# Rework of the kernel tail: the last two tiles' layer-0 products, their PSUM evacuation and their output stores

A Trainium2 kernel in raw Bass, reviewed for correctness before it was run.

## The reference

~~~python
import numpy as np
import jax
import jax.numpy as jnp
def _softmax(x, axis=-1):
    return jax.nn.softmax(x, axis=axis)
def _gelu(x):
    return jax.nn.gelu(x, approximate=True)
def _silu(x):
    return jax.nn.silu(x)
def _sigmoid(x):
    return jax.nn.sigmoid(x)
def _layernorm(x, axis=-1, eps=1e-05):
    m = jnp.mean(x, axis=axis, keepdims=True)
    v = jnp.var(x, axis=axis, keepdims=True)
    return (x - m) / jnp.sqrt(v + eps)
def _scatter_add(tgt, idx, src, axis=0):
    return tgt.at[idx].add(src)
def _segment_sum(src, seg, n):
    return jax.ops.segment_sum(src, seg, n)
kernel_name = 'mk_cond_resid_d2_seqx_r4_1a746b'
def setup_inputs(seed: int=0):
    np.random.seed(seed)
    _w = jnp.asarray
    def _rec_inputs():
        import jax
        import jax.numpy as jnp
        _rk = jax.random.key(seed)
        x = -7.109e-05 + 0.9999 * jax.random.normal(jax.random.fold_in(_rk, 1), (32, 64, 512), jnp.float32)
        _lenS = 64 - jax.random.randint(jax.random.fold_in(_rk, 7), (32,), 0, max(1, 64 // 4) + 1, jnp.int32)
        _lenS2 = 64 - jax.random.randint(jax.random.fold_in(_rk, 8), (32,), 0, max(1, 64 // 4) + 1, jnp.int32)
        itok_B_1_198 = jax.random.randint(jax.random.fold_in(_rk, 11), (32,), 1, 199, jnp.int32)
        itok_B_0_6 = jax.random.randint(jax.random.fold_in(_rk, 12), (32,), 0, 7, jnp.int32)
        return (x, itok_B_1_198, itok_B_0_6)
    x, itok_B_1_198, itok_B_0_6 = _rec_inputs()
    def _L0_cond_setup():
        import jax, jax.numpy as jnp
        import numpy as np
        B, C, T = (128, 64, 512)
        S, D = (200, 64)
        key = jax.random.key(seed)
        k1, k2, k3 = jax.random.split(key, 3)
        x = jax.random.normal(k1, (B, C, T), dtype=jnp.float32)
        conditions = jax.random.randint(k2, (B,), 0, S, dtype=jnp.int64)
        weights = jax.random.normal(k3, (S, C, D), dtype=jnp.float32) / jnp.sqrt(jnp.float32(C))
        return {'x': x, 'conditions': conditions, 'weights': weights}
    _L0_cond_all = _L0_cond_setup()
    _L0_cond_in = {k: v for k, v in _L0_cond_all.items() if k in ('weights',)}
    del _L0_cond_all
    def _L1_cond_setup():
        import jax, jax.numpy as jnp
        import numpy as np
        B, T, D_IN, D_OUT = (16, 512, 512, 512)
        N_ADAPTERS, RANK = (8, 16)
        key = jax.random.key(seed)
        k_x, k_w, k_a, k_b, k_s, k_idx = jax.random.split(key, 6)
        x = jax.random.normal(k_x, (B, T, D_IN), dtype=jnp.float32)
        W = jax.random.normal(k_w, (D_OUT, D_IN), dtype=jnp.float32) * (1.0 / np.sqrt(D_IN))
        A = jax.random.normal(k_a, (N_ADAPTERS, RANK, D_IN), dtype=jnp.float32) * 0.02
        Bm = jax.random.normal(k_b, (N_ADAPTERS, D_OUT, RANK), dtype=jnp.float32) * 0.02
        scalings = jnp.ones((N_ADAPTERS,), dtype=jnp.float32)
        adapter_idx = jax.random.randint(k_idx, (B,), 0, N_ADAPTERS, dtype=jnp.int32)
        return {'x': x, 'W': W, 'A': A, 'Bm': Bm, 'scalings': scalings, 'adapter_idx': adapter_idx}
    _L1_cond_all = _L1_cond_setup()
    _L1_cond_in = {k: v for k, v in _L1_cond_all.items() if k in ('W', 'A', 'Bm', 'scalings')}
    del _L1_cond_all
    return {'x': x, 'itok_B_1_198': itok_B_1_198, 'itok_B_0_6': itok_B_0_6, 'L0_cond_weights': _L0_cond_in['weights'], 'L1_cond_W': _L1_cond_in['W'], 'L1_cond_A': _L1_cond_in['A'], 'L1_cond_Bm': _L1_cond_in['Bm'], 'L1_cond_scalings': _L1_cond_in['scalings']}
def reference(x, itok_B_1_198, itok_B_0_6, L0_cond_weights, L1_cond_W, L1_cond_A, L1_cond_Bm, L1_cond_scalings):
    import jax
    import jax.numpy as jnp
    def _L0_cond_ref(x, conditions, weights):
        import jax, jax.numpy as jnp
        import numpy as np
        B, C, T = (128, 64, 512)
        S, D = (200, 64)
        w = weights[conditions]
        return jnp.einsum('bct,bcd->bdt', x, w)
    def _L1_cond_ref(x, W, A, Bm, scalings, adapter_idx):
        import jax, jax.numpy as jnp
        import numpy as np
        B, T, D_IN, D_OUT = (16, 512, 512, 512)
        N_ADAPTERS, RANK = (8, 16)
        H = jnp.einsum('btd,od->bto', x, W)
        A_b = A[adapter_idx]
        B_b = Bm[adapter_idx]
        s_b = scalings[adapter_idx]
        xa = jnp.einsum('btd,brd->btr', x, A_b)
        delta = jnp.einsum('btr,bor->bto', xa, B_b)
        delta = jax.lax.stop_gradient(delta * s_b[:, None, None])
        return H + delta
    x = x + _L0_cond_ref(x, itok_B_1_198, L0_cond_weights)
    x = x + _L1_cond_ref(x, L1_cond_W, L1_cond_A, L1_cond_Bm, L1_cond_scalings, itok_B_0_6)
    return x
_drawn_inputs = setup_inputs
def setup_inputs(seed=0):
    import zlib
    import numpy as np
    out = dict(_drawn_inputs(seed))
    spreads = {'L1_cond_scalings': (1.0, 0.2)}
    factors = {}
    for name, (base, spread) in spreads.items():
        noise = np.random.default_rng([zlib.crc32(name.encode()), seed]).standard_normal(out[name].shape)
        drawn = base * np.exp(spread * noise) if base else spread * noise
        out[name] = jnp.asarray(drawn.astype(out[name].dtype))
    for name, factor in factors.items():
        out[name] = (out[name] * factor).astype(out[name].dtype)
    return out
~~~

## The kernel before

This version passed the check below.

~~~python
from contextlib import ExitStack
import concourse.bass as bass
from concourse import mybir
def adapted_residual_kernel(nc, xt, heads, w0, head_a, head_b, head_c, head_d, w_late_t, a_t, b_t, out):
    fp32 = mybir.dt.float32
    fp32r = mybir.dt.float32r
    int32 = mybir.dt.int32
    ALU = mybir.AluOpType
    ACT = mybir.ActivationFunctionType
    ds = bass.ds
    EARLY = 3
    P, WIDTH = xt.shape[1:]
    TILES = xt.shape[0] + EARLY
    C = w0.shape[1]
    PER = P // C
    K = WIDTH // P
    ADAPTERS, RANK, OUT = b_t.shape
    AC = PER * RANK
    ROW = AC + OUT + AC
    HALF = (OUT + AC) // 2
    LATE = OUT - HALF
    BANK = 512
    GROUPS = 4
    XBUFS = 3
    BBUFS = 4
    WARM_UP = 8
    READ = 2
    LOW_V, LOW_B, LOW_U = 1, 2, 3
    PLAIN = 2
    AHEAD = 6
    FIRST = (AC, 0)
    A_BANK = (1, 0)
    A_AT = BANK - HALF
    Z_PARTS = (((BANK - HALF, 0, HALF), (0, HALF, OUT - HALF)),
               ((BANK - HALF + AC, 0, HALF - AC), (0, HALF - AC, HALF)))
    BANK_AT = (BANK - HALF, 0)
    RAW_A = (AC + LATE, 0)
    HH, HL, LH = 0, 1, 2
    PRODUCTS = [(n, k) for n in (HH, LH, HL) for k in range(K)]
    ROWS = (K - 1, *range(K // 2, K - 1), *range(0, K // 2))
    LOWER, UPPER = (0, K // 2), (K // 2, K)
    HEADS = (head_a, head_b, head_c, head_d)
    HEAD_AT = [sum(h.shape[1] for h in HEADS[:i]) for i in range(len(HEADS) + 1)]
    X_HALF = K // 2 * P
    W_AT = (HEAD_AT[0] + X_HALF, HEAD_AT[2])
    X_AT = ((HEAD_AT[0], HEAD_AT[2] + 2 * HALF), (HEAD_AT[1] + HALF, HEAD_AT[3]),
            (HEAD_AT[3] + X_HALF, HEAD_AT[3] + 2 * X_HALF))
    PIECES = (((0, HALF), LOWER), ((0, HALF), UPPER), ((HALF, OUT), UPPER), ((HALF, OUT), LOWER))
    DIAGONAL = ((1, 2 * P, HALF), (2, 0, P), (3, P, 2 * P), (1, HALF, 3 * P), (0, 3 * P, 4 * P))
    ADDED = (1, 3, 0, 5)
    BATCHES = ((0, 1), (1, 2)) + tuple((t, t + 2) for t in range(2, TILES, 2))
    BATCH_OF = [next(i for i, (a, b) in enumerate(BATCHES) if a <= t < b) for t in range(TILES)]
    ctx = ExitStack()
    with ctx:
        def sb(name, shape, dt):
            return ctx.enter_context(nc.sbuf_tensor(name, shape, dt))
        def ps(name, shape):
            return ctx.enter_context(nc.psum_tensor(name, shape, fp32))
        def sem(name):
            return ctx.enter_context(nc.semaphore(name))
        index_sb = sb("index_sb", [1, 2 * TILES * PER], int32)
        ident = sb("ident", [P, P], fp32)
        own_rank = sb("own_rank", [P, PER, RANK], fp32)
        group_sb = sb("group_sb", [P, GROUPS], fp32)
        warmed = sb("warmed", [1, 1], fp32)
        head = sb("head", [P, HEAD_AT[-1]], fp32)
        w_late = sb("w_late", [P, K, AC + LATE + AC], fp32)
        moving = sb("moving", [P, 2, K, ROW], fp32r)
        a_scales = sb("a_scales", [P, ADAPTERS * K * RANK + ADAPTERS], fp32)
        a_scaled = sb("a_scaled", [P, ADAPTERS, K * RANK], fp32)
        a_table = sb("a_table", [P, ADAPTERS, 2, K * RANK], fp32r)
        b_raw = sb("b_raw", [P, BBUFS, OUT], fp32)
        b_high = sb("b_high", [P, 2, OUT], fp32r)
        b_stack = sb("b_stack", [P, 2, OUT], fp32r)
        x_raw = sb("x_raw", [P, TILES - EARLY, WIDTH], fp32)
        x_high = sb("x_high", [P, XBUFS, WIDTH], fp32r)
        x_low = sb("x_low", [P, XBUFS, WIDTH], fp32r)
        w0_sb = sb("w0_sb", [P, TILES, P], fp32)
        w0_parts = sb("w0_parts", [P, TILES, 2, P], fp32r)
        low_rank = sb("low_rank", [P, 2, PER, RANK, GROUPS], fp32)
        own_low_rank = sb("own_low_rank", [P, PER, RANK], fp32)
        low_rank_parts = sb("low_rank_parts", [P, 2, PER, RANK, GROUPS], fp32r)
        v_high = sb("v_high", [P, 2, P], fp32r)
        v_rest = sb("v_rest", [P, P], fp32)
        v_stack = sb("v_stack", [P, 2, P], fp32r)
        z_high = sb("z_high", [P, 2, OUT], fp32r)
        z_low = sb("z_low", [P, 2, OUT], fp32r)
        z_plain = sb("z_plain", [P, PLAIN, OUT], fp32)
        out_sb = sb("out_sb", [P, TILES, OUT], fp32)
        z_ps = [ps(f"z_ps{i}", [P, 2, BANK]) for i in range(2)]
        out_ps = [ps(f"out_ps{i}", [P, OUT]) for i in range(2)]
        v_ps = [ps(f"v_ps{i}", [P, BANK]) for i in range(2)]
        index_loaded = sem("index_loaded")
        head_loaded = [sem(f"head_loaded{i}") for i in range(len(HEADS))]
        w_late_loaded = sem("w_late_loaded")
        x_loaded = [head_loaded[3]] + [sem(f"x_loaded{t}") for t in range(EARLY, TILES)]
        a_loaded = sem("a_loaded")
        b_loaded = [sem(f"b_loaded{i}") for i in range(BBUFS)]
        w0_loaded = [sem(f"w0_loaded{i}") for i in range(len(BATCHES))]
        ident_step = sem("ident_step")
        ident_ready = sem("ident_ready")
        own_rank_ready = sem("own_rank_ready")
        w0_cleared = sem("w0_cleared")
        w_diag = sem("w_diag")
        w_high_ready = sem("w_high_ready")
        w_low_ready = sem("w_low_ready")
        a_scaled_ready = sem("a_scaled_ready")
        a_high_ready = sem("a_high_ready")
        a_ready = sem("a_ready")
        raw_cols_ready = sem("raw_cols_ready")
        a_cols_ready = sem("a_cols_ready")
        b_high_ready = sem("b_high_ready")
        groups_ready = sem("groups_ready")
        b_stack_ready = sem("b_stack_ready")
        x_high_ready = sem("x_high_ready")
        x_low_ready = sem("x_low_ready")
        w0_added = sem("w0_added")
        w0_high_ready = sem("w0_high_ready")
        w0_low_ready = sem("w0_low_ready")
        a_bank_done = sem("a_bank_done")
        w_bank_done = sem("w_bank_done")
        plain_bank_done = [sem(f"plain_bank_done{t}") for t in range(PLAIN)]
        plain_rank_ready = [sem(f"plain_rank_ready{t}") for t in range(PLAIN)]
        low_rank_ready = sem("low_rank_ready")
        rank_high_ready = sem("rank_high_ready")
        rank_parts_ready = sem("rank_parts_ready")
        v_rest_ready = sem("v_rest_ready")
        v_done = sem("v_done")
        v_high_ready = sem("v_high_ready")
        v_ready = sem("v_ready")
        z_plain_ready = [sem(f"z_plain_ready{t}") for t in range(PLAIN)]
        z_high_ready = [sem("z_high_a_ready"), sem("z_high_w_ready")]
        z_low_ready = [sem("z_low_a_ready"), sem("z_low_w_ready")]
        out_done = sem("out_done")
        out_ready = sem("out_ready")
        last_done = sem("last_done")
        last_ready = sem("last_ready")
        stored = sem("stored")
        a_raw = a_scales[:, 0:ADAPTERS * K * RANK].rearrange("p (a n) -> p a n", a=ADAPTERS)
        scale_sb = a_scales[:, ADAPTERS * K * RANK:]
        A_PART, W_PART = 0, 1
        def x_block(t, k):
            at = X_AT[t][k // (K // 2)] + k % (K // 2) * P
            return head[:, at:at + P]
        def x_of(t):
            return head[:, X_AT[t][0]:X_AT[t][0] + WIDTH] if t < EARLY else x_raw[:, t - EARLY, :]
        def w_rows(p):
            (c0, _), (k0, k1) = PIECES[p]
            if c0:
                return w_late[:, k0:k1, AC:AC + LATE]
            return head[:, W_AT[p]:W_AT[p] + 2 * HALF].rearrange("p (k n) -> p k n", k=K // 2)
        def w_block(k, c0, c1):
            if c0 >= HALF:
                return w_late[:, k, AC + c0 - HALF:AC + c1 - HALF]
            at = W_AT[k // (K // 2)] + k % (K // 2) * HALF
            return head[:, at + c0:at + c1]
        block = ctx.enter_context(nc.Block())
        def read_indices(eng, kind, t, count, tiles):
            _, values = nc.values_load_multi_w_load_instructions(
                index_sb[0:1, PER * (TILES * kind + t):PER * (TILES * kind + t + tiles)], engines=(eng.engine,), min_val=0, max_val=count - 1)
            return [values[PER * i:PER * (i + 1)] for i in range(tiles)]
        def side(t):
            return 0 if t < PLAIN else t % 2
        def bank_of(t, part):
            return A_BANK[side(t)] if part == A_PART else 1 - A_BANK[side(t)]
        def z_part(t, part):
            bank = bank_of(t, part)
            at, col, n = Z_PARTS[side(t)][bank]
            if t < PLAIN and part == A_PART and RAW_A[t] == 0:
                at += AC
            return z_ps[t % 2][:, bank, at:at + n], col, n
        @block.sync
        def _(sync):
            def load_x(t):
                sync.dma_start(x_raw[:, t - EARLY, :], xt[t - EARLY]).then_inc(x_loaded[t - 2], 16)
            def load_w0(which, t):
                for s in range(PER):
                    sync.dma_start(w0_sb[s * C:(s + 1) * C, t, s * C:(s + 1) * C],
                                   w0[ds(which[s], 1), :, :].rearrange("a c d -> (a c) d"),
                                   ).then_inc(w0_loaded[BATCH_OF[t]], 16)
            def store(t):
                sync.wait_ge(out_ready, t + 1)
                sync.dma_start(out[PER * t:PER * (t + 1), :, :].rearrange("s c l -> (s c) l"),
                               out_sb[:, t, :]).then_inc(stored, 16)
            sync.dma_start(index_sb[:], heads.rearrange("(a n) -> a n", a=1)).then_inc(index_loaded, 16)
            sync.dma_start(head[:, HEAD_AT[1]:HEAD_AT[2]], head_b).then_inc(head_loaded[1], 16)
            sync.dma_start(head[:, HEAD_AT[3]:HEAD_AT[4]], head_d).then_inc(head_loaded[3], 16)
            sync.dma_start(w_late[:, :, AC:AC + LATE], w_late_t).then_inc(w_late_loaded, 16)
            sync.wait_ge(index_loaded, 16)
            which = read_indices(sync, 0, 0, w0.shape[0], 2 * READ)
            sync.wait_ge(w0_cleared, 1)
            load_w0(which[0], 0)
            load_w0(which[1], 1)
            load_x(3)
            load_w0(which[2], 2)
            load_w0(which[3], 3)
            for t in range(4, TILES):
                if t % READ == 0:
                    which = read_indices(sync, 0, t, w0.shape[0], READ)
                load_x(t)
                load_w0(which[t % READ], t)
                if t >= AHEAD:
                    store(t - AHEAD)
            for t in range(TILES - AHEAD, TILES - 1):
                store(t)
            last = TILES - 1
            _, col, n = z_part(last, W_PART)
            sync.wait_ge(last_ready, 1)
            sync.dma_start(out[PER * last:, :, col:col + n].rearrange("s c l -> (s c) l"),
                           out_sb[:, last, col:col + n]).then_inc(stored, 16)
        @block.gpsimd
        def _(pool):
            nc.gpsimd.memset(ident[:], 0.0).then_inc(ident_step, 1)
            pool.wait_ge(ident_step, 1)
            nc.gpsimd.affine_select(out=ident[:], in_=ident[:], compare_op=ALU.not_equal, fill=1.0,
                                    base=0, pattern=[[-1, P]], channel_multiplier=1).then_inc(ident_ready, 1)
            def take_a(which, t):
                at = 0 if t % 2 else AC + OUT
                if t >= PLAIN + 2:
                    pool.wait_ge(a_bank_done, t - 1 - PLAIN)
                for s in range(PER):
                    dst = moving[:, :, :, at + s * RANK:at + (s + 1) * RANK].rearrange("p h k r -> p (h k) r")
                    src = a_table[:, ds(which[s], 1), :, :].rearrange("p a h (k r) -> p (a h k) r", k=K)
                    nc.gpsimd.tensor_copy(dst, src.bitcast(fp32)).then_inc(a_cols_ready, 1)
            def load_b(which, t):
                if t >= BBUFS:
                    pool.wait_ge(b_stack_ready, t - BBUFS + 1)
                for s in range(PER):
                    pool.dma_start(b_raw[s * C:(s + 1) * C, t % BBUFS, :],
                                   b_t[ds(which[s], 1), :, :].rearrange("a r (g n) -> (a r) g n", g=1)
                                   .to_broadcast([RANK, GROUPS, OUT]),
                                   ).then_inc(b_loaded[t % BBUFS], 16)
            def add_identity(i):
                first, end = BATCHES[i]
                pool.wait_ge(w0_loaded[i], 16 * PER * (end - first))
                every = ident[:].rearrange("p (a q) -> p a q", a=1).to_broadcast([P, end - first, P])
                nc.gpsimd.tensor_tensor(out=w0_sb[:, first:end, :], in0=w0_sb[:, first:end, :], in1=every,
                                        op=ALU.add).then_inc(w0_added, 1)
            nc.gpsimd.memset(w0_sb[:], 0.0).then_inc(w0_cleared, 1)
            pool.wait_ge(ident_ready, 1)
            pool.wait_ge(index_loaded, 16)
            which = read_indices(pool, 1, 0, ADAPTERS, 2 * READ)
            pool.wait_ge(a_loaded, 16)
            load_b(which[0], 0)
            load_b(which[1], 1)
            add_identity(0)
            add_identity(1)
            load_b(which[2], 2)
            pool.wait_ge(a_ready, 1)
            take_a(which[2], 2)
            load_b(which[3], 3)
            add_identity(BATCH_OF[3])
            take_a(which[3], 3)
            for t in range(4, TILES):
                if t % READ == 0:
                    which = read_indices(pool, 1, t, ADAPTERS, READ)
                else:
                    add_identity(BATCH_OF[t])
                load_b(which[t % READ], t)
                take_a(which[t % READ], t)
        @block.scalar
        def _(act):
            act.dma_start(head[:, HEAD_AT[0]:HEAD_AT[1]], head_a).then_inc(head_loaded[0], 16)
            act.dma_start(head[:, HEAD_AT[2]:HEAD_AT[3]], head_c).then_inc(head_loaded[2], 16)
            act.dma_start(a_scales[:], a_t).then_inc(a_loaded, 16)
            nc.scalar.activation(warmed[:], nc.const_aps.tensor(1.0, [1, 1], fp32), ACT.Copy)
            act.wait_ge(index_loaded, 16)
            first = read_indices(act, 1, 0, ADAPTERS, PLAIN)
            def high_of_w(p):
                (c0, c1), (k0, k1) = PIECES[p]
                if p < 2:
                    act.wait_ge(head_loaded[0], 16)
                    act.wait_ge(head_loaded[p + 1], 16)
                else:
                    act.wait_ge(w_late_loaded, 16)
                if ADDED[p]:
                    act.wait_ge(w_diag, ADDED[p])
                nc.scalar.activation(moving[:, 0, k0:k1, AC + c0:AC + c1], w_rows(p),
                                     ACT.Copy).then_inc(w_high_ready, 1)
            def take_raw_a(t):
                at = RAW_A[t]
                for s in range(PER):
                    dst = w_late[:, :, at + s * RANK:at + (s + 1) * RANK]
                    src = a_raw[:, ds(first[t][s], 1), :].rearrange("p a (k r) -> p (a k) r", k=K)
                    nc.scalar.activation(dst, src, ACT.Copy,
                                         scale=scale_sb[:, ds(first[t][s], 1)]).then_inc(raw_cols_ready, 1)
            def high_of_z(t, part):
                z, col, n = z_part(t, part)
                if part == A_PART:
                    act.wait_ge(low_rank_ready, t - PLAIN + 1)
                else:
                    act.wait_ge(w_bank_done, t + 1)
                if t >= PLAIN + 2:
                    act.wait_ge(out_done, t - 1)
                nc.scalar.activation(z_high[:, t % 2, col:col + n], z, ACT.Copy).then_inc(z_high_ready[part], 1)
            def take_z(t, part):
                z, col, n = z_part(t, part)
                if part == A_PART:
                    act.wait_ge(plain_rank_ready[t], 1)
                else:
                    act.wait_ge(w_bank_done, t + 1)
                nc.scalar.activation(z_plain[:, t, col:col + n], z, ACT.Copy).then_inc(z_plain_ready[t], 1)
            def high_of_b(t):
                act.wait_ge(b_loaded[t % BBUFS], 16 * PER * (t // BBUFS + 1))
                if t >= 2:
                    act.wait_ge(b_stack_ready, t - 1)
                nc.scalar.activation(b_high[:, t % 2, :], b_raw[:, t % BBUFS, :], ACT.Copy,
                                     scale=group_sb[:, LOW_B:LOW_B + 1]).then_inc(b_high_ready, 1)
            def high_of_x(t):
                act.wait_ge(x_loaded[t - 2], 16)
                if t >= PLAIN + XBUFS:
                    act.wait_ge(w_bank_done, t - XBUFS + 1)
                nc.scalar.activation(x_high[:, t % XBUFS, :], x_of(t), ACT.Copy).then_inc(x_high_ready, 1)
            def high_of_v(t):
                act.wait_ge(v_done, t + 1)
                if t >= 2:
                    act.wait_ge(v_ready, t - 1)
                nc.scalar.activation(v_high[:, t % 2, :], v_ps[t % 2][:, 0:P], ACT.Copy,
                                     scale=group_sb[:, LOW_V:LOW_V + 1]).then_inc(v_high_ready, 1)
            def high_of_w0(i):
                first, end = BATCHES[i]
                act.wait_ge(w0_added, i + 1)
                nc.scalar.activation(w0_parts[:, first:end, 0, :], w0_sb[:, first:end, :],
                                     ACT.Copy).then_inc(w0_high_ready, 1)
            def high_of_low_rank(t):
                act.wait_ge(low_rank_ready, t - PLAIN + 1)
                if t >= PLAIN + 2:
                    act.wait_ge(v_done, t - 1)
                each = own_low_rank[:].rearrange("p s (r g) -> p s r g", g=1).to_broadcast([P, PER, RANK, LOW_U])
                nc.scalar.activation(low_rank_parts[:, t % 2, :, :, 0:LOW_U], each, ACT.Copy).then_inc(rank_high_ready, 1)
            def take_out(t):
                act.wait_ge(out_done, t + 1)
                nc.scalar.activation(out_sb[:, t, :], out_ps[t % 2][:], ACT.Copy).then_inc(out_ready, 1)
            high_of_w(0)
            high_of_w(1)
            high_of_x(2)
            take_z(0, W_PART)
            act.wait_ge(a_loaded, 16)
            take_raw_a(0)
            take_z(1, W_PART)
            high_of_w(2)
            high_of_w(3)
            take_raw_a(1)
            act.wait_ge(a_scaled_ready, 1)
            nc.scalar.activation(a_table[:, :, 0, :], a_scaled[:], ACT.Copy).then_inc(a_high_ready, 1)
            take_z(0, A_PART)
            high_of_z(2, W_PART)
            high_of_v(0)
            act.wait_ge(groups_ready, 2)
            high_of_b(0)
            high_of_x(3)
            high_of_b(1)
            take_z(1, A_PART)
            high_of_w0(BATCH_OF[2])
            high_of_v(1)
            take_out(0)
            high_of_low_rank(2)
            high_of_z(2, A_PART)
            high_of_x(4)
            high_of_v(2)
            high_of_b(2)
            take_out(1)
            last = TILES - 1
            for t in range(3, last):
                if t > 3:
                    high_of_z(t - 1, W_PART)
                if t + 2 < TILES:
                    high_of_x(t + 2)
                high_of_low_rank(t)
                high_of_z(t, A_PART)
                high_of_b(t)
                high_of_v(t)
                take_out(t - 1)
                if t % 2:
                    high_of_w0(BATCH_OF[t + 1])
            high_of_z(last - 1, W_PART)
            high_of_b(last)
            high_of_low_rank(last)
            high_of_z(last, A_PART)
            high_of_v(last)
            high_of_z(last, W_PART)
            take_out(last - 1)
            _, col, n = z_part(last, A_PART)
            act.wait_ge(out_done, last + 1)
            nc.scalar.activation(out_sb[:, last, col:col + n], out_ps[last % 2][:, 0:n],
                                 ACT.Copy).then_inc(out_ready, 1)
            act.wait_ge(out_ready, TILES)
            act.dma_start(out[PER * last:, :, col:col + n].rearrange("s c l -> (s c) l"),
                          out_sb[:, last, col:col + n]).then_inc(stored, 16)
            act.wait_ge(stored, 16 * (TILES + 1))
        @block.vector
        def _(dve):
            def add_diagonal(i):
                k, c0, c1 = DIAGONAL[i]
                if c0 >= HALF:
                    dve.wait_ge(w_late_loaded, 16)
                else:
                    dve.wait_ge(head_loaded[(0, 1, 2, 2)[k]], 16)
                diag = w_block(k, c0, c1)
                nc.vector.tensor_tensor(out=diag, in0=diag, in1=ident[:, c0 - ROWS[k] * P:c1 - ROWS[k] * P],
                                        op=ALU.add).then_inc(w_diag, 1)
            def low_of_x(t):
                dve.wait_ge(x_high_ready, t - PLAIN + 1)
                nc.vector.tensor_tensor(out=x_low[:, t % XBUFS, :], in0=x_of(t),
                                        in1=x_high[:, t % XBUFS, :].bitcast(fp32),
                                        op=ALU.subtract).then_inc(x_low_ready, 1)
            def low_of_w(p):
                (c0, c1), (k0, k1) = PIECES[p]
                dve.wait_ge(w_high_ready, p + 1)
                nc.vector.tensor_tensor(out=moving[:, 1, k0:k1, AC + c0:AC + c1], in0=w_rows(p),
                                        in1=moving[:, 0, k0:k1, AC + c0:AC + c1].bitcast(fp32),
                                        op=ALU.subtract).then_inc(w_low_ready, 1)
            def low_of_w0(i):
                first, end = BATCHES[i]
                dve.wait_ge(w0_high_ready, i - BATCH_OF[PLAIN] + 1)
                nc.vector.tensor_tensor(out=w0_parts[:, first:end, 1, :], in0=w0_sb[:, first:end, :],
                                        in1=w0_parts[:, first:end, 0, :].bitcast(fp32),
                                        op=ALU.subtract).then_inc(w0_low_ready, 1)
            def low_of_z(t, part):
                z, col, n = z_part(t, part)
                dve.wait_ge(z_high_ready[part], t - PLAIN + 1)
                if t >= PLAIN + 2:
                    dve.wait_ge(out_done, t - 1)
                nc.vector.tensor_tensor(out=z_low[:, t % 2, col:col + n], in0=z,
                                        in1=z_high[:, t % 2, col:col + n].bitcast(fp32),
                                        op=ALU.subtract).then_inc(z_low_ready[part], 1)
            def low_of_b(t):
                dve.wait_ge(b_high_ready, t + 1)
                if t >= 2:
                    dve.wait_ge(out_done, t - 1)
                nc.vector.tensor_tensor(out=b_stack[:, t % 2, :], in0=b_raw[:, t % BBUFS, :],
                                        in1=b_high[:, t % 2, :].bitcast(fp32),
                                        op=ALU.subtract).then_inc(b_stack_ready, 1)
            def take_low_rank(t):
                if t < PLAIN:
                    dve.wait_ge(plain_bank_done[t], 1)
                else:
                    dve.wait_ge(a_bank_done, t - PLAIN + 1)
                if t >= PLAIN + 1:
                    dve.wait_ge(rank_parts_ready, t - PLAIN)
                at = 0 if t < PLAIN and RAW_A[t] == 0 else A_AT
                u = z_ps[t % 2][:, A_BANK[side(t)], at:at + AC]
                if t < PLAIN:
                    each = u.rearrange("p (s r g) -> p s r g", s=PER, g=1).to_broadcast([P, PER, RANK, LOW_U])
                    own = own_rank[:].rearrange("p s (r g) -> p s r g", g=1).to_broadcast([P, PER, RANK, LOW_U])
                    nc.vector.tensor_tensor(out=low_rank[:, t, :, :, 0:LOW_U], in0=each, in1=own,
                                            op=ALU.mult).then_inc(plain_rank_ready[t], 1)
                else:
                    nc.vector.tensor_tensor(out=own_low_rank[:], in0=u.rearrange("p (s r) -> p s r", s=PER),
                                            in1=own_rank[:], op=ALU.mult).then_inc(low_rank_ready, 1)
            def low_of_low_rank(t):
                dve.wait_ge(rank_high_ready, t - PLAIN + 1)
                nc.vector.tensor_tensor(out=low_rank_parts[:, t % 2, :, :, LOW_U], in0=own_low_rank[:],
                                        in1=low_rank_parts[:, t % 2, :, :, 0].bitcast(fp32),
                                        op=ALU.subtract).then_inc(rank_parts_ready, 1)
            def low_of_v(t):
                dve.wait_ge(v_high_ready, t + 1)
                if t >= 2:
                    dve.wait_ge(out_done, t - 1)
                dst = v_stack[:, t % 2, :] if t < PLAIN else v_rest[:]
                nc.vector.tensor_tensor(out=dst, in0=v_ps[t % 2][:, 0:P], in1=v_high[:, t % 2, :].bitcast(fp32),
                                        op=ALU.subtract).then_inc(v_ready if t < PLAIN else v_rest_ready, 1)
                if t >= PLAIN:
                    dve.wait_ge(v_rest_ready, t - PLAIN + 1)
                    nc.vector.scalar_tensor_tensor(out=v_stack[:, t % 2, :], in0=v_ps[t % 2][:, P:2 * P],
                                                   scalar=group_sb[:, LOW_V:LOW_V + 1], in1=v_rest[:],
                                                   op0=ALU.mult, op1=ALU.add).then_inc(v_ready, 1)
            nc.vector.memset(own_rank[:], 0.0).then_inc(own_rank_ready, 1)
            nc.vector.memset(low_rank[:], 0.0).then_inc(own_rank_ready, 1)
            dve.wait_ge(own_rank_ready, 2)
            for s in range(PER):
                nc.vector.memset(own_rank[s * C:(s + 1) * C, s, :], 1.0).then_inc(own_rank_ready, 1)
            dve.wait_ge(ident_ready, 1)
            for g in (LOW_B, LOW_V):
                rows = ident[:].rearrange("p (a r g) -> p g a r", g=GROUPS, r=RANK)[:, g, :, :]
                nc.vector.tensor_reduce(out=group_sb[:, g:g + 1], in_=rows, axis=mybir.AxisListType.XY,
                                        op=ALU.add).then_inc(groups_ready, 1)
            add_diagonal(0)
            add_diagonal(1)
            add_diagonal(2)
            low_of_w(0)
            low_of_w(1)
            low_of_x(2)
            dve.wait_ge(a_loaded, 16)
            every = scale_sb.rearrange("p (a q) -> p a q", q=1).to_broadcast([P, ADAPTERS, K * RANK])
            nc.vector.tensor_tensor(out=a_scaled[:], in0=a_raw, in1=every, op=ALU.mult).then_inc(a_scaled_ready, 1)
            add_diagonal(3)
            add_diagonal(4)
            low_of_w(2)
            low_of_w(3)
            dve.wait_ge(a_high_ready, 1)
            nc.vector.tensor_tensor(out=a_table[:, :, 1, :], in0=a_scaled[:],
                                    in1=a_table[:, :, 0, :].bitcast(fp32),
                                    op=ALU.subtract).then_inc(a_ready, 1)
            dve.wait_ge(own_rank_ready, 2 + PER)
            take_low_rank(0)
            low_of_z(2, W_PART)
            low_of_v(0)
            low_of_b(0)
            take_low_rank(1)
            low_of_x(3)
            low_of_b(1)
            low_of_v(1)
            low_of_w0(BATCH_OF[2])
            take_low_rank(2)
            low_of_low_rank(2)
            low_of_z(2, A_PART)
            low_of_x(4)
            low_of_v(2)
            low_of_b(2)
            last = TILES - 1
            for t in range(3, last):
                if t > 3:
                    low_of_z(t - 1, W_PART)
                take_low_rank(t)
                low_of_low_rank(t)
                low_of_z(t, A_PART)
                if t + 2 < TILES:
                    low_of_x(t + 2)
                low_of_b(t)
                low_of_v(t)
                if t % 2:
                    low_of_w0(BATCH_OF[t + 1])
            low_of_z(last - 1, W_PART)
            take_low_rank(last)
            low_of_low_rank(last)
            low_of_z(last, A_PART)
            low_of_b(last)
            low_of_v(last)
            low_of_z(last, W_PART)
            _, col, n = z_part(last, W_PART)
            dve.wait_ge(last_done, 1)
            nc.vector.tensor_copy(out_sb[:, last, col:col + n], v_ps[(last + 1) % 2][:, 0:n]).then_inc(last_ready, 1)
        @block.tensor
        def _(pe):
            def z_bank(t, part):
                bank = bank_of(t, part)
                return z_ps[t % 2][:, bank, BANK_AT[bank]:BANK_AT[bank] + HALF]
            def plain_products(t, part, ks):
                for n, k in ks:
                    at = min(RAW_A[t], AC)
                    w = w_late[:, k, at:at + LATE + AC] if part == A_PART else w_block(k, 0, HALF)
                    last = nc.tensor.matmul(z_bank(t, part), x_block(t, k), w, start=(n == 0), stop=(n == K - 1))
                return last
            def products(t, part, which):
                at = FIRST[side(t)] + bank_of(t, part) * HALF
                for n, k in which:
                    x = x_low if n == LH else x_high
                    if (n, k) == (HH, 0):
                        pe.wait_ge(x_high_ready, t - PLAIN + 1)
                    if (n, k) == (LH, 0):
                        pe.wait_ge(x_low_ready, t - PLAIN + 1)
                    last = nc.tensor.matmul(z_bank(t, part), x[:, t % XBUFS, k * P:(k + 1) * P],
                                            moving[:, int(n == HL), k, at:at + HALF],
                                            start=((n, k) == PRODUCTS[0]), stop=((n, k) == PRODUCTS[-1]))
                return last
            def a_bank(t):
                pe.wait_ge(a_cols_ready, PER * (t - PLAIN + 1))
                if t - 2 < PLAIN:
                    pe.wait_ge(z_plain_ready[t - 2], 2)
                else:
                    pe.wait_ge(z_low_ready[A_PART], t - 1 - PLAIN)
                products(t, A_PART, PRODUCTS).then_inc(a_bank_done, 1)
            def w_bank(t, first, end):
                if first == 0 and t - 2 >= PLAIN:
                    pe.wait_ge(z_low_ready[W_PART], t - 1 - PLAIN)
                last = products(t, W_PART, PRODUCTS[first:end])
                if end == len(PRODUCTS):
                    last.then_inc(w_bank_done, 1)
            def weigh_low_rank(t):
                if t < PLAIN:
                    pe.wait_ge(plain_rank_ready[t], 1)
                    pe.wait_ge(w0_added, BATCH_OF[t] + 1)
                else:
                    pe.wait_ge(rank_parts_ready, t - PLAIN + 1)
                    pe.wait_ge(w0_low_ready, BATCH_OF[t] - BATCH_OF[PLAIN] + 1)
                if t >= 2:
                    pe.wait_ge(v_ready, t - 1)
                if t < PLAIN:
                    nc.tensor.matmul(v_ps[t][:, 0:P], low_rank[:, t].rearrange("p s r g -> p (s r g)"),
                                     w0_sb[:, t, :], start=True, stop=True).then_inc(v_done, 1)
                else:
                    nc.tensor.matmul(v_ps[t % 2][:, 0:2 * P],
                                     low_rank_parts[:, t % 2].rearrange("p s r g -> p (s r g)"),
                                     w0_parts[:, t].rearrange("p h n -> p (h n)"),
                                     start=True, stop=True).then_inc(v_done, 1)
            def add_low_rank(t, dst, col, n, stop):
                pe.wait_ge(v_ready, t + 1)
                pe.wait_ge(b_stack_ready, t + 1)
                return nc.tensor.matmul(dst, v_stack[:, t % 2, :], b_stack[:, t % 2, col:col + n],
                                        start=False, stop=stop)
            def plain_layer0(t):
                pe.wait_ge(w0_added, BATCH_OF[t] + 1)
                pe.wait_ge(z_plain_ready[t], 2)
                nc.tensor.matmul(out_ps[t % 2][:], w0_sb[:, t, :], z_plain[:, t, :], start=True, stop=False)
                add_low_rank(t, out_ps[t % 2][:], 0, OUT, True).then_inc(out_done, 1)
            def layer0(t, dst, col, n, parts):
                pe.wait_ge(w0_low_ready, BATCH_OF[t] - BATCH_OF[PLAIN] + 1)
                for part in parts:
                    pe.wait_ge(z_high_ready[part], t - PLAIN + 1)
                nc.tensor.matmul(dst, w0_parts[:, t, 0, :], z_high[:, t % 2, col:col + n], start=True, stop=False)
                nc.tensor.matmul(dst, w0_parts[:, t, 1, :], z_high[:, t % 2, col:col + n], start=False, stop=False)
                add_low_rank(t, dst, col, n, False)
                for part in parts:
                    pe.wait_ge(z_low_ready[part], t - PLAIN + 1)
                return nc.tensor.matmul(dst, w0_parts[:, t, 0, :], z_low[:, t % 2, col:col + n], start=False, stop=True)
            def whole_layer0(t):
                pe.wait_ge(out_ready, t - 1)
                layer0(t, out_ps[t % 2][:], 0, OUT, (A_PART, W_PART)).then_inc(out_done, 1)
            ones = nc.const_aps.tensor(1.0, [P, P], fp32)
            for _ in range(WARM_UP):
                nc.tensor.matmul(v_ps[1][:, 0:P], ones, ones, start=True, stop=True)
            in_turn = list(enumerate(range(K)))
            without_diagonal_first = list(enumerate((*range(K // 2, K), *reversed(range(K // 2)))))
            pe.wait_ge(head_loaded[0], 16)
            plain_products(0, W_PART, in_turn[:1])
            pe.wait_ge(head_loaded[1], 16)
            plain_products(1, W_PART, in_turn[:1])
            pe.wait_ge(w_diag, 1)
            plain_products(0, W_PART, in_turn[1:2])
            plain_products(1, W_PART, in_turn[1:2])
            pe.wait_ge(w_diag, 2)
            plain_products(0, W_PART, in_turn[2:3])
            pe.wait_ge(w_diag, 3)
            plain_products(0, W_PART, in_turn[3:]).then_inc(w_bank_done, 1)
            pe.wait_ge(head_loaded[3], 16)
            plain_products(1, W_PART, in_turn[2:]).then_inc(w_bank_done, 1)
            pe.wait_ge(z_plain_ready[0], 1)
            pe.wait_ge(w_high_ready, 2)
            w_bank(2, 0, 2 * K)
            pe.wait_ge(raw_cols_ready, PER)
            pe.wait_ge(w_late_loaded, 16)
            plain_products(0, A_PART, without_diagonal_first[:2])
            pe.wait_ge(w_diag, 4)
            plain_products(0, A_PART, without_diagonal_first[2:3])
            pe.wait_ge(w_diag, 5)
            plain_products(0, A_PART, without_diagonal_first[3:]).then_inc(plain_bank_done[0], 1)
            pe.wait_ge(w_low_ready, 2)
            w_bank(2, 2 * K, 3 * K)
            weigh_low_rank(0)
            pe.wait_ge(raw_cols_ready, 2 * PER)
            plain_products(1, A_PART, without_diagonal_first).then_inc(plain_bank_done[1], 1)
            plain_layer0(0)
            weigh_low_rank(1)
            pe.wait_ge(w_low_ready, len(PIECES))
            a_bank(2)
            plain_layer0(1)
            weigh_low_rank(2)
            last = TILES - 1
            for t in range(3, last):
                a_bank(t)
                w_bank(t, 0, 2 * K)
                whole_layer0(t - 1)
                weigh_low_rank(t)
                w_bank(t, 2 * K, 3 * K)
            a_bank(last)
            w_bank(last, 0, 2 * K)
            weigh_low_rank(last)
            w_bank(last, 2 * K, 3 * K)
            whole_layer0(last - 1)
            pe.wait_ge(out_ready, last - 1)
            _, col, n = z_part(last, A_PART)
            layer0(last, out_ps[last % 2][:, 0:n], col, n, (A_PART,)).then_inc(out_done, 1)
            pe.wait_ge(v_ready, last)
            _, col, n = z_part(last, W_PART)
            layer0(last, v_ps[(last + 1) % 2][:, 0:n], col, n, (W_PART,)).then_inc(last_done, 1)
def kernel(x, itok_B_1_198, itok_B_0_6, L0_cond_weights, L1_cond_W, L1_cond_A, L1_cond_Bm, L1_cond_scalings):
    import numpy as np
    import concourse.bacc as bacc
    from concourse import mybir as mb
    from concourse.bass_utils import run_bass_kernel_spmd
    n_adapters, rank, d_in = L1_cond_A.shape
    samples, c, _ = x.shape
    P = 128
    K = d_in // P
    per = P // c
    rows = [K - 1, *range(K // 2, K - 1), *range(0, K // 2)]
    out_w = np.asarray(L1_cond_W).shape[0]
    half = (out_w + per * rank) // 2
    xs = np.asarray(x).reshape(samples // per, P, K, P).transpose(0, 3, 2, 1)[:, :, rows, :]
    ws = np.asarray(L1_cond_W).T.reshape(K, P, out_w)[rows].transpose(1, 0, 2)
    def side_by_side(*parts):
        return np.concatenate([a.reshape(P, -1) for a in parts], axis=1)
    low, high = slice(0, K // 2), slice(K // 2, K)
    arrays = {
        "xt": xs[3:].reshape(samples // per - 3, P, d_in),
        "heads": np.concatenate([np.asarray(itok_B_1_198), np.asarray(itok_B_0_6)]),
        "w0": np.asarray(L0_cond_weights),
        "head_a": side_by_side(xs[0][:, low], ws[:, 0, :half]),
        "head_b": side_by_side(ws[:, 1, :half], xs[1][:, low]),
        "head_c": side_by_side(ws[:, high, :half], xs[0][:, high]),
        "head_d": side_by_side(xs[1][:, high], xs[2]),
        "w_late_t": ws[:, :, half:],
        "a_t": np.concatenate([
            np.asarray(L1_cond_A).reshape(n_adapters, rank, K, P)[:, :, rows].transpose(3, 0, 2, 1).reshape(
                P, n_adapters * K * rank),
            np.broadcast_to(np.asarray(L1_cond_scalings), (P, n_adapters))], axis=1),
        "b_t": np.asarray(L1_cond_Bm).transpose(0, 2, 1),
    }
    arrays = {name: np.ascontiguousarray(a) for name, a in arrays.items()}
    out_shape = np.asarray(x).shape
    nc = bacc.Bacc("TRN2", target_bir_lowering=False, num_devices=1)
    args = [nc.dram_tensor(name, a.shape, mb.dt.from_np(a.dtype), kind="ExternalInput").ap()
            for name, a in arrays.items()]
    args.append(nc.dram_tensor("out", out_shape, mb.dt.float32, kind="ExternalOutput").ap())
    adapted_residual_kernel(nc, *args)
    result = run_bass_kernel_spmd(nc, [arrays], core_ids=[0])
    return result.results[0]["out"]
~~~

## The change

The change shortens the drain at the end of the kernel. Tile 14's layer-0 product is computed as two 256-column halves, so that ScalarE can copy out the first half, and sync can start storing it, while TensorE computes the second. The final tile's two evacuations swap engines: VectorE takes the first columns from `out_ps`, and ScalarE takes the remaining columns from `v_ps` and issues their store itself. New semaphores `half_done`, `half_ready` and `first_ready` carry the finer steps, and the final `stored` count grows to match.

~~~diff
--- before.py
+++ after.py
@@ -132,9 +132,12 @@
         z_high_ready = [sem("z_high_a_ready"), sem("z_high_w_ready")]
         z_low_ready = [sem("z_low_a_ready"), sem("z_low_w_ready")]
         out_done = sem("out_done")
         out_ready = sem("out_ready")
+        half_done = sem("half_done")
+        half_ready = sem("half_ready")
         last_done = sem("last_done")
+        first_ready = sem("first_ready")
         last_ready = sem("last_ready")
         stored = sem("stored")
         a_raw = a_scales[:, 0:ADAPTERS * K * RANK].rearrange("p (a n) -> p a n", a=ADAPTERS)
         scale_sb = a_scales[:, ADAPTERS * K * RANK:]
@@ -200,15 +203,21 @@
                 load_x(t)
                 load_w0(which[t % READ], t)
                 if t >= AHEAD:
                     store(t - AHEAD)
-            for t in range(TILES - AHEAD, TILES - 1):
+            last = TILES - 1
+            for t in range(TILES - AHEAD, last - 1):
                 store(t)
-            last = TILES - 1
-            _, col, n = z_part(last, W_PART)
-            sync.wait_ge(last_ready, 1)
-            sync.dma_start(out[PER * last:, :, col:col + n].rearrange("s c l -> (s c) l"),
-                           out_sb[:, last, col:col + n]).then_inc(stored, 16)
+            def store_columns(t, col, n):
+                sync.dma_start(out[PER * t:PER * (t + 1), :, col:col + n].rearrange("s c l -> (s c) l"),
+                               out_sb[:, t, col:col + n]).then_inc(stored, 16)
+            sync.wait_ge(half_ready, 1)
+            store_columns(last - 1, 0, OUT // 2)
+            sync.wait_ge(out_ready, last)
+            store_columns(last - 1, OUT // 2, OUT // 2)
+            _, col, n = z_part(last, A_PART)
+            sync.wait_ge(first_ready, 1)
+            store_columns(last, col, n)
         @block.gpsimd
         def _(pool):
             nc.gpsimd.memset(ident[:], 0.0).then_inc(ident_step, 1)
             pool.wait_ge(ident_step, 1)
@@ -378,17 +387,22 @@
             high_of_low_rank(last)
             high_of_z(last, A_PART)
             high_of_v(last)
             high_of_z(last, W_PART)
-            take_out(last - 1)
-            _, col, n = z_part(last, A_PART)
-            act.wait_ge(out_done, last + 1)
-            nc.scalar.activation(out_sb[:, last, col:col + n], out_ps[last % 2][:, 0:n],
+            act.wait_ge(half_done, 1)
+            nc.scalar.activation(out_sb[:, last - 1, 0:OUT // 2], out_ps[(last - 1) % 2][:, 0:OUT // 2],
+                                 ACT.Copy).then_inc(half_ready, 1)
+            act.wait_ge(out_done, last)
+            nc.scalar.activation(out_sb[:, last - 1, OUT // 2:], out_ps[(last - 1) % 2][:, OUT // 2:],
                                  ACT.Copy).then_inc(out_ready, 1)
-            act.wait_ge(out_ready, TILES)
+            _, col, n = z_part(last, W_PART)
+            act.wait_ge(last_done, 1)
+            nc.scalar.activation(out_sb[:, last, col:col + n], v_ps[(last + 1) % 2][:, 0:n],
+                                 ACT.Copy).then_inc(last_ready, 1)
+            act.wait_ge(last_ready, 1)
             act.dma_start(out[PER * last:, :, col:col + n].rearrange("s c l -> (s c) l"),
                           out_sb[:, last, col:col + n]).then_inc(stored, 16)
-            act.wait_ge(stored, 16 * (TILES + 1))
+            act.wait_ge(stored, 16 * (TILES + 2))
         @block.vector
         def _(dve):
             def add_diagonal(i):
                 k, c0, c1 = DIAGONAL[i]
@@ -527,11 +541,11 @@
             low_of_z(last, A_PART)
             low_of_b(last)
             low_of_v(last)
             low_of_z(last, W_PART)
-            _, col, n = z_part(last, W_PART)
-            dve.wait_ge(last_done, 1)
-            nc.vector.tensor_copy(out_sb[:, last, col:col + n], v_ps[(last + 1) % 2][:, 0:n]).then_inc(last_ready, 1)
+            _, col, n = z_part(last, A_PART)
+            dve.wait_ge(out_done, last + 1)
+            nc.vector.tensor_copy(out_sb[:, last, col:col + n], out_ps[last % 2][:, 0:n]).then_inc(first_ready, 1)
         @block.tensor
         def _(pe):
             def z_bank(t, part):
                 bank = bank_of(t, part)
@@ -656,9 +670,13 @@
             a_bank(last)
             w_bank(last, 0, 2 * K)
             weigh_low_rank(last)
             w_bank(last, 2 * K, 3 * K)
-            whole_layer0(last - 1)
+            pe.wait_ge(out_ready, last - 2)
+            layer0(last - 1, out_ps[(last - 1) % 2][:, 0:OUT // 2], 0, OUT // 2,
+                   (A_PART, W_PART)).then_inc(half_done, 1)
+            layer0(last - 1, out_ps[(last - 1) % 2][:, OUT // 2:], OUT // 2, OUT // 2,
+                   (A_PART, W_PART)).then_inc(out_done, 1)
             pe.wait_ge(out_ready, last - 1)
             _, col, n = z_part(last, A_PART)
             layer0(last, out_ps[last % 2][:, 0:n], col, n, (A_PART,)).then_inc(out_done, 1)
             pe.wait_ge(v_ready, last)
~~~

## The check

The check is the build for the chip, then a run in the instruction-level simulator with its race detector on. The run must end, and the outputs must be finite and agree with the reference within bounds. The ways it can end:

A. it passes
B. a data race: two accesses to the same memory (SBUF, PSUM or DRAM) that nothing orders, a PSUM bank conflict among them
C. a semaphore race: a wait that different increments can meet, or an increment or clear that is not ordered with a wait and can change what the wait sees
D. deadlock or hang: instructions wait on each other for ever, whether the build finds the cycle, the simulator stops, or the run times out
E. NaN or inf turns up in an output or on the way
F. wrong values: finite, but they differ from the reference by more than the check allows
G. a read of memory that was never written or still holds another tile's data, or an access out of bounds
H. the build refuses the kernel: no space, an operand or instruction that the hardware rules do not allow, or a check of the builder such as low-precision accumulation
I. the chip stops the program with an error

## The review, before the run

Constants: TILES = 16, `last` = 15, OUT = 512, HALF = 272, AC = 32. The eight PSUM banks are four for `z_ps`, two for `out_ps` and two for `v_ps`. Each `out_ps[i]` is `[P, 512]` fp32, exactly one 2 KiB bank.

**Least trusted: `out_ps[0]` during tile 14.**
- `layer0(last - 1, out_ps[(last - 1) % 2][:, 0:OUT // 2], ...)` ends with `.then_inc(half_done, 1)`.
- TensorE then goes straight to the second `layer0` on `out_ps[0][:, OUT // 2:]`. Its waits (`w0_low_ready`, `z_high_ready`, `v_ready`, `b_stack_ready`, `z_low_ready`) were all met by the first half, so nothing holds it.
- ScalarE meanwhile passes `act.wait_ge(half_done, 1)` and reads `out_ps[0][:, 0:OUT // 2]`.
- The columns are disjoint (0–255 against 256–511), but the bank and all 128 partitions are the same.
- Nothing orders the ScalarE read with the second half's four matmuls. `half_ready` is awaited only by sync, never by TensorE.

The Trainium skill's PSUM page says a TensorE write and a ScalarE access in one bank and quadrant collide even at disjoint columns, and that ordering must be by bank. Here the overlap is the purpose of the split. Four 256-column matmuls run beside a 256-column ACT copy, so the windows should also meet in time.

The rest of the kernel keeps the bank rule:
- `high_of_z` waits on `low_rank_ready` for the A part, `take_z` on `plain_rank_ready[t]` for the A part, and `low_of_z` on `z_high_ready[part]`, so ScalarE does not read a z bank while VectorE reads it.
- The final tile puts its second half in `v_ps[(last + 1) % 2]`, a different bank from its first.
- Tile 14 is the only place where one tile's layer-0 product has two accumulation groups in one bank and a reader between them.

**Written bits.** The second half's `start=True` clears bits over the whole bank, including columns 0–255. That group is already complete and the clear does not touch data, so values survive. A checker that treats the start as touching the whole region would only add to the conflict above.

**`out_ready`.** `take_out` runs for tiles 0–13, giving 14, and tile 14's second half gives 15.
- TensorE waits for 13 before tile 14, so tile 12 has left `out_ps[0]`. It waits for 14 before tile 15, so tile 13 has left `out_ps[1]`.
- Sync waits for 15 before the second-half store. The old wait for 16 is gone. Safe.

**`out_done`.** Tile 14 increments it once, on its second half, reaching 15. Tile 15's A part reaches 16. ScalarE waits for 15 and VectorE for 16. Safe.

**`stored`.** There are 14 whole stores, two halves and one A-part store on sync, plus one W-part store on ScalarE. That is 18 × 16 = 288 = 16 × (TILES + 2). Safe.

**Final tile columns.** The A part gives column 0, n = 240; the W part gives column 240, n = 272. Together they cover 512. VectorE reads `out_ps[1][:, 0:240]` and ScalarE reads `v_ps[0][:, 0:272]`, matching what TensorE wrote. Safe.

**`v_ps[0]` reuse.** `pe.wait_ge(v_ready, last)` means tile 14's v has been consumed. Safe.

**Other tail overlaps.** ScalarE's second-half read of `out_ps[0]` runs beside writes to `out_ps[1]`. VectorE's read of `out_ps[1]` runs beside writes to `v_ps[0]`. These are different banks. Safe.

**Deadlock.** ScalarE reaches `half_done` after `high_of_z(last, W_PART)`, whose `w_bank_done` TensorE raises before tile 14's halves. TensorE's `out_ready` waits depend only on earlier ScalarE work. No cycle.

**Stores and numerics.** Each `out_sb` range is written before its DMA, through `half_ready`, `out_ready`, `first_ready` or `last_ready`. Splitting columns does not change any sum. Shapes and slices follow forms already used for the last tile.

Everything except the shared bank closes. The remaining doubt is whether the race check works by bank or only by bytes.

Chances: A 23%, B 68%, C 2%, D 1%, E 1%, F 1%, G 2%, H 1%, I 1%.
Forecast: B.

## The result

The version failed with a data race.

~~~text
PsumBankConflict: PSUM bank conflict (core 0): Activation READ(out_ps0) and the earlier PE WRITE(out_ps0) both use PSUM bank 4, partitions 0-31, and nothing orders them: the earlier instruction is PE instruction #436 and engine Activation is only synchronized with PE instructions through #432. Two engines may not access one 2048-byte PSUM bank within the same 32-partition quadrant at the same time, reads included and whether or not their bytes overlap (here partitions 0-127 on PE and 0-127 on Activation): the bank is one single-ported RAM per partition and the hardware does not arbitrate. On trn2 the NEFF runs to completion and NRT reports TRAINIUM_NC_ERROR_TYPE_PSUM_COLLISION (NRT_EXEC_COMPLETED_WITH_ERR, code 1004), a colliding read can return corrupted data and a colliding Activation or DVE write is mostly dropped; measured for every pairing of a PE write, an Activation read or write and a DVE read or write in one block, clean across quadrants and across banks. Order the two with a semaphore wait, or put them on different banks. (neuron-cc's scheduler fences such pairs, in a pass concourse does not run; Tile serializes the accesses to each PSUM bank.)
Prior Instruction I-2751 :  PE Matmult wait:S[z_low_w_ready]>=13 out=[dt.float32@out_ps0_set+256:[[512, 128], [1, 256]]] in=[dt.float32r@z_low_set+256:[[1024, 128], [1, 256]], dt.float32r@w0_parts_set+3584:[[4096, 128], [1, 128]]] start_tensor_calc=False stop_tensor_calc=True tile_size=(128, 128) tile_position=(0, 0)  update:S[out_done]++1
Current Instruction I-1680 : ACT Activation wait:S[half_done]>=1 out=[dt.float32@out_sb_set+7168:[[8192, 128], [1, 256]]] in=[dt.float32@out_ps0_set:[[512, 128], [1, 256]], 0, 1, 0] func=ActivationFunctionType.Copy  update:S[half_ready]++1
~~~

## The repair

A later version passed the same check. Against the failing version:

~~~diff
--- before.py
+++ after.py
@@ -392,7 +392,7 @@
             nc.scalar.activation(out_sb[:, last - 1, 0:OUT // 2], out_ps[(last - 1) % 2][:, 0:OUT // 2],
                                  ACT.Copy).then_inc(half_ready, 1)
             act.wait_ge(out_done, last)
-            nc.scalar.activation(out_sb[:, last - 1, OUT // 2:], out_ps[(last - 1) % 2][:, OUT // 2:],
+            nc.scalar.activation(out_sb[:, last - 1, OUT // 2:], z_ps[(last - 1) % 2][:, 0, 0:OUT // 2],
                                  ACT.Copy).then_inc(out_ready, 1)
             _, col, n = z_part(last, W_PART)
             act.wait_ge(last_done, 1)
@@ -674,7 +674,7 @@
             pe.wait_ge(out_ready, last - 2)
             layer0(last - 1, out_ps[(last - 1) % 2][:, 0:OUT // 2], 0, OUT // 2,
                    (A_PART, W_PART)).then_inc(half_done, 1)
-            layer0(last - 1, out_ps[(last - 1) % 2][:, OUT // 2:], OUT // 2, OUT // 2,
+            layer0(last - 1, z_ps[(last - 1) % 2][:, 0, 0:OUT // 2], OUT // 2, OUT // 2,
                    (A_PART, W_PART)).then_inc(out_done, 1)
             pe.wait_ge(out_ready, last - 1)
             _, col, n = z_part(last, A_PART)
~~~

## Which parts matter

Each of these was run through the same check:

- only the part of the repair at lines 395 to 395 (from `nc.scalar.activation(out_sb[:, last - 1, OUT // 2:], out_ps[(last - 1)`) of the failing version: failed with a data race, as before
- only the part of the repair at lines 677 to 677 (from `layer0(last - 1, out_ps[(last - 1) % 2][:, OUT // 2:], OUT // 2, OUT /`) of the failing version: gave wrong values ("output 0 (32, 64, 512): relative error 2.370e-01 (under 2e-2 is asked for); farthest at (28, 46, 425): -5.41956090927124 for 6.69373893737793")

## Why

**The lines at fault.** Tile 14's layer-0 product is split into two column halves that share `out_ps[0]`. That tensor is 512 fp32 columns wide, which is one whole 2 KiB bank.
- TensorE finishes the first half with `.then_inc(half_done, 1)`. It then issues the second half into `out_ps[(last - 1) % 2][:, OUT // 2:]`.
- ScalarE passes `act.wait_ge(half_done, 1)` and reads `out_ps[(last - 1) % 2][:, 0:OUT // 2]`.

After `half_done`, no wait on TensorE depends on that read. Every semaphore the second half waits on already stood high enough for the first half. `half_ready`, which marks the end of the read, is awaited only by sync. The columns are disjoint, but the bank and all 128 partitions are shared.

**The message.**
- The ACT instruction waits on `half_done`, reads `out_ps0_set` for 256 columns and writes `out_sb_set+7168`. 7168 = 14 × 512, so this is tile 14's first-half copy.
- The PE instruction writes `out_ps0_set+256`, reads `w0_parts_set+3584` (14 × 256) and updates `out_done`. Its wait `z_low_w_ready>=13` is 14 − 2 + 1. It is the last of the second half's four matmuls.
- "only synchronized with PE instructions through #432" against #436 fits `half_done` on the fourth matmul before it, if only matmuls are counted.
- The tool says bytes need not overlap. The message names one matmul, but the code leaves the other three of the second half just as unordered.

**The repair.** Two lines move the second half to `z_ps[(last - 1) % 2][:, 0, 0:OUT // 2]`.
- The TensorE line (677) removes the conflict. ScalarE's first-half read now has `out_ps[0]` to itself, because tile 15's layer-0 products, the only TensorE work after tile 14's, write `out_ps[1]` and `v_ps[0]`.
- The ScalarE line (395) makes the second copy read where the result now lies.

Run alone, line 395 failed with the same data race, since TensorE still wrote `out_ps[0]`.

Run alone, line 677 gave wrong values and no race was reported. The second copy then read columns 256–511 of `out_ps[0]`, which tile 12 wrote last. The farthest element, (28, 46, 425), is in tile 14 (samples 28 and 29) and in the second half. Stale data in 1/32 of the output would give about √(2/32) = 0.25 as a norm ratio. The reported 2.370e-01 is close, though the tool does not say how it computes the figure.

**Cure, not silence.** The two engines now use different banks, and the borrowed bank is free. Bank 0 of `z_ps[0]` held tile 14's W part, because `A_BANK[0]` is 1. Its last readers are `high_of_z(14, W_PART)` and `low_of_z(14, W_PART)`. Tile 14's first half already waits for both through `z_high_ready` and `z_low_ready` of the W part. Tile 15 uses `z_ps[1]`, so nothing writes the borrowed bank again. `act.wait_ge(out_done, last)` still orders the second copy after its writer.

**Not involved.** The engine swap on the last tile, the split stores, `first_ready`, and the `stored` count of `16 * (TILES + 2)` all stayed as they were in the version that passed.

**Not settled.** The failing run stopped at the race, so it does not show whether its values would have been right. Making TensorE wait on `half_ready` before the second half should also order the pair, at the cost of the overlap; not run.

## On a chip

Yes, if the two accesses overlap in time: the Trainium skill's PSUM page reports that a TensorE write with a ScalarE read in one bank and quadrant raises `PSUM_COLLISION`, ends with status 1004 and can return wrong data, disjoint columns included. This kernel was not run on a chip, so how often its short windows would meet is not shown.

## The review in hindsight

The forecast and the named place were both right. The deciding step was to ask what holds TensorE after `half_done`. The review found that the second half's waits "were all met by the first half" and that "`half_ready` is awaited only by sync, never by TensorE".

It then compared the accesses by bank and partitions, not by columns, so the disjoint halves did not count as safety.

It left open "whether the race check works by bank or only by bytes". The tool message answers that: it reports the pair "whether or not their bytes overlap". The review's closures about lines that the repair left alone agree with the repaired version, which kept those lines and passed. Those about the second half in `out_ps[0]` were not tested by it, because the repair moved that half.

## What to carry to other kernels

When one PSUM tile is split so that a reader starts on one half while TensorE fills the other, compare the accesses by bank and 32-partition quadrant, not by columns. Give the second half another bank, or order the two with a wait: TensorE waits for the reader, or the reader waits until the second half is done. A borrowed bank must have had all its earlier readers and writers on other engines waited for and must hold no open accumulation group, and the copy out must move with the write: moving only one of the two lines here gave either the same race or another tile's old values.
